# A change to a kernel

A Trainium2 kernel in raw Bass. Each change is traced through the code before it is run; then its result is given, and at the end why.

## The inputs

The reference program's inputs, by name, type and shape:

~~~text
x: float32 [64, 64, 256]
cond_1024: float32 [64, 256]
L0_cond_Wx: float32 [256, 1024]
L0_cond_Wh: float32 [256, 1024]
L0_cond_b: float32 [1024]
L0_ffn_w_gate: float32 [768, 256]
L0_ffn_w_up: float32 [768, 256]
L0_ffn_w_down: float32 [256, 768]
L1_cond_Wx: float32 [256, 256]
L1_cond_Wh: float32 [256, 256]
L1_cond_b: float32 [256]
L1_ffn_router_w: float32 [256, 8]
L1_ffn_router_b: float32 [8]
L1_ffn_sw1: float32 [256, 512]
L1_ffn_sb1: float32 [512]
L1_ffn_sw2: float32 [512, 256]
L1_ffn_sb2: float32 [256]
L1_ffn_rw1: float32 [8, 256, 512]
L1_ffn_rb1: float32 [8, 512]
L1_ffn_rw2: float32 [8, 512, 256]
L1_ffn_rb2: float32 [8, 256]
~~~

## The kernel

This version passes the check below. Parts that the changes do not touch are left out, as marked.

~~~python
from contextlib import ExitStack
import concourse.bass as bass
from concourse import mybir
ALU = mybir.AluOpType
ACT = mybir.ActivationFunctionType
AX = mybir.AxisListType
F32 = mybir.dt.float32
F16 = mybir.dt.float16
I16 = mybir.dt.int16
U16 = mybir.dt.uint16
I32 = mybir.dt.int32
U32 = mybir.dt.uint32
ds = bass.ds
P = 128
N = 64
T = 64
D = 256
KD = D // P
SC = KD * N
TILES = T // 2
GATES = 4 * D
I0 = 768
IT = I0 // P
H1 = 512
HT = H1 // P
E = 8
SLOTS = E + 1
SUPERS = 8
# ... lines 29 to 33 left out
BLOCK = 1024
# ... lines 35 to 39 left out
WS = 256.0
# ... lines 41 to 44 left out
REGION = T * N
TOP_K = 2
HALVES = 2
UROWS = HALVES * P
UNITS = T * N * TOP_K // UROWS + E
# ... lines 50 to 54 left out
NOWHERE = 1.0e6
K_DST, K_LANE, K_BASE, K_UNIT = 0, TILES, TILES + HALVES, TILES + HALVES + E
K_COLS = K_UNIT + UNITS
def mixed_layers(nc, a, rows_dram, pairs_dram, out):
    with ExitStack() as ctx:
        def sb(name, shape, dt):
            return ctx.enter_context(nc.sbuf_tensor(name, shape, dt))
        def sem(name):
            return ctx.enter_context(nc.semaphore(name))
        ps = ctx.enter_context(nc.psum_tensor("ps", [P, 8, 512], F32))
# ... lines 65 to 67 left out
        xh = sb("xh", [P, T * SC], F16)
        xl = sb("xl", [P, T * SC], F16)
# ... lines 70 to 74 left out
        rx_l = sb("rx_l", [P, KD * D], F16)
        rh_h = sb("rh_h", [P, KD * D], F16)
        rh_l = sb("rh_l", [P, KD * D], F16)
        tmp = sb("tmp", [P, 4096], F32)
        ident = sb("ident", [P, P], F32)
        ones_row = sb("ones_row", [1, P], F32)
        cstate = sb("cstate", [P, 2 * SC], F32)
        r0 = sb("r0", [P, 2, SC], F16)
        sel1 = sb("sel1", [2 * BIAS_SLOTS1, SC], F16)
        braw1 = sb("braw1", [2 * BIAS_SLOTS1, P], F32)
        bhi1 = sb("bhi1", [2 * BIAS_SLOTS1, P], F16)
# ... lines 86 to 109 stand in the diff
        ones16 = sb("ones16", [P, P], F16)
        chosen = sb("chosen", [P, 4, E], F16)
# ... lines 112 to 126 stand in the diff
        wx_l = part(1024, 1024).bitcast(F16)
        wh_h = part(2048, 1024).bitcast(F16)
        wh_l = part(3072, 1024).bitcast(F16)
        wn = part(4096, PIECES * D).rearrange("p (q c) -> p q c", c=D)
        wx_raw = part(8704, 2048)
        wh_raw = part(10752, 2048)
        rx_raw = part(12800, 512)
        rh_raw = part(13312, 512)
        gc = part(13824, 4 * SC)
        og = part(14336, SC)
        cell = gc[:, 3 * SC:4 * SC]
# ... lines 138 to 153 left out
        EXP = 4096
        H1_AT = SLOTS * EXP
        def h1(part_, ht):
            at = H1_AT + part_ * 2048 + ht * 512
            return big16[:, at:at + 512]
# ... lines 159 to 162 left out
        empty32 = empty.bitcast(F32)
        spare = wt_l[:, :, :].rearrange("p q c -> p (q c)").bitcast(F32)[:, 512:]
        count = spare[:, 0:6 * E].rearrange("p (i e) -> p i e", e=E)
        place = spare[:, 48:48 + 4 * E].rearrange("p (t e) -> p t e", e=E)
        place_j = spare[:, 80:80 + 4 * TOP_K * E].rearrange("p (t j e) -> p t j e", j=TOP_K, e=E)
        tiles_i = spare[:, 144:144 + E].bitcast(I32)
# ... lines 169 to 174 stand in the diff
                for u in range(RING)]
        XT = 2 * KD * UROWS
        xrt = [xl[:, u * XT:(u + 1) * XT] for u in range(2)]
        H = HT * UROWS
        h1r = [xl[:, 2 * XT + 2 * u * H:2 * XT + 2 * (u + 1) * H] for u in range(2)]
        hfr = [tmp[:, 2048 + u * H:2048 + (u + 1) * H] for u in range(2)]
        yr = [tmp[:, u * HALVES * D:(u + 1) * HALVES * D] for u in range(RING)]
        reached = tmp[:, 3072:3072 + UNITS * E].rearrange("p (i e) -> p i e", e=E)
        pairs = big[:, 0:SUPERS * 2048].rearrange("p (s t c) -> p s t c", s=SUPERS, t=4)
        block_v = big[:, :].rearrange("p (b c) -> p b c", c=BLOCK)
        d_x0, d_x1, d_cond, d_wx, d_wh, d_b, d_ffn, d_rnn, d_moe_small, d_out = (
            sem(s) for s in ("d_x0", "d_x1", "d_cond", "d_wx", "d_wh", "d_b", "d_ffn", "d_rnn", "d_moe_small", "d_out"))
        d_stage = [sem("d_stage1"), sem("d_stage2")]
        const_step = sem("const_step")
        cond_t = sem("cond_t")
        prep_v = sem("prep_v")
        h_hi = sem("h_hi")
# ... lines 192 to 216 left out
        d_super = [sem(f"d_super{i}") for i in range(SUPERS)]
        placed_sum, row_ps, row_copied, row_tail, row_idx, filled = (
            sem(s) for s in ("placed_sum", "row_ps", "row_copied", "row_tail", "row_idx", "filled"))
        table, rows_go, result_go = sem("table"), sem("rows_go"), sem("result_go")
# ... lines 221 to 224 left out
        summed = sem("summed")
        up1, gelu, split_hi, split_lo, down1, added = (
            sem(s) for s in ("up1", "gelu", "split_hi", "split_lo", "down1", "added"))
        route, route_step, route_z, route_e, w9_done, w9_tr, w9t_done, route_c, carried = (
            sem(s) for s in ("route", "route_step", "route_z", "route_e", "w9_done", "w9_tr", "w9t_done", "route_c", "carried"))
        CONSTS = 9
# ... lines 231 to 237 stand in the diff
        def col(c):
            return sc[:, c:c + 1]
        def w0_parts():
            for hi, lo, raw, scale in ((wx_h, wx_l, wx_raw, WS), (wh_h, wh_l, wh_raw, WS / 2)):
                hv, lv, rv = (v.rearrange("p (k c) -> p k c", k=KD) for v in (hi, lo, raw))
                for c0, c1, f in ((0, 3 * D, 0.5), (3 * D, 4 * D, 1.0)):
                    yield hv[:, :, c0:c1], lv[:, :, c0:c1], rv[:, :, c0:c1], scale * f
# ... lines 245 to 247 left out
        def _(sp):
            sp.dma_start(cond_n[:, :], a["cond_1024"]).then_inc(d_cond, 16)
            first = TILES // 8
            for j0, j1, s in ((0, first, d_x0), (first, TILES, d_x1)):
                for tt in range(2):
                    sp.dma_start(xn[tt * N:(tt + 1) * N, j0:j1, :],
                                 x_dram.rearrange("n (j tt) d -> tt n j d", tt=2)[tt, :, j0:j1, :]).then_inc(s, 16)
                if j0 == 0:
# ... lines 256 to 260 left out
                    for half in range(2):
                        at = half * BIAS_SLOTS0
                        sp.dma_start(braw0[at:at + 4, :], b0[0:4, :]).then_inc(d_b, 16)
                        sp.dma_start(braw0[at + 4:at + 6, :], b0[6:8, :]).then_inc(d_b, 16)
                        sp.dma_start(braw0[at + 6:at + 8, :], b0[4:6, :]).then_inc(d_b, 16)
                        at = half * BIAS_SLOTS1
                        sp.dma_start(braw1[at:at + BIAS_SLOTS1, :], b1).then_inc(d_b, 16)
            sp.dma_start(wn[:, 0:IT, :], a["L0_ffn_w_gate"].rearrange("(q p) c -> p q c", p=P)).then_inc(d_ffn, 16)
            sp.dma_start(wn[:, IT:2 * IT, :], a["L0_ffn_w_up"].rearrange("(q p) c -> p q c", p=P)).then_inc(d_ffn, 16)
            sp.dma_start(wn[:, 2 * IT:3 * IT, :].rearrange("p (o s) c -> p o (s c)", o=KD),
                         a["L0_ffn_w_down"].rearrange("(o p) c -> p o c", p=P)).then_inc(d_ffn, 16)
            for dst, name in ((rx_raw, "L1_cond_Wx"), (rh_raw, "L1_cond_Wh")):
                sp.dma_start(dst.rearrange("p (k c) -> p k c", k=KD),
                             a[name].rearrange("(k p) c -> p k c", p=P)).then_inc(d_rnn, 16)
            sp.dma_start(wr_raw[:, :].rearrange("p (k c) -> p k c", k=KD),
                         a["L1_ffn_router_w"].rearrange("(k p) c -> p k c", p=P)).then_inc(d_rnn, 16)
            sp.dma_start(rb_all[:, :], a["L1_ffn_router_b"].rearrange("(a e) -> a e", a=1).broadcast_to([P, E])).then_inc(d_rnn, 16)
# ... lines 278 to 285 stand in the diff
            st2 = stage[:, 1, :].rearrange("p (k c) -> p k c", k=HT)
            sp.wait_ge(o_lo, BLOCKS)
            for q in range(SLOTS):
                e = (q + E) % SLOTS
                s1 = w1_v[:, e] if e < E else a["L1_ffn_sw1"].rearrange("(k p) c -> p k c", p=P)
                s2 = w2_v[:, e] if e < E else a["L1_ffn_sw2"].rearrange("(k p) c -> p k c", p=P)
                for m, (dst, src) in enumerate(((st1, s1), (st2, s2))):
                    if q:
                        sp.wait_ge(e_lo, 2 * q + m - 1)
                    sp.dma_start(dst, src).then_inc(d_stage[m], 16)
            sp.wait_ge(d_rows, 16 * (TOP_K * TILES + 1))
            sp.wait_ge(table, TABLE_STEPS)
# ... lines 298 to 301 left out
            def refill(g, u):
                sp.wait_ge(u_dst, RING * g + u - RING + 1)
                load(RING * g + u, u)
            for i in range(E):
                sp.wait_ge(d_fill[i], 16 * HALVES)
# ... lines 307 to 313 left out
            sp.wait_ge(u_down, UNITS)
            sp.wait_ge(u_y, UNITS)
            for u in range(RING):
                sp.wait_ge(u_out[u], 16 * HALVES * (UNITS // RING))
            for s in range(SUPERS):
                for tt in range(2):
                    sp.dma_start(pairs[tt * N:(tt + 1) * N, s, :, :],
                                 pairs_dram.rearrange("(n j tt two) d -> tt n j (two d)", tt=2, two=2, n=N)[
                                     tt, :, 4 * s:4 * s + 4, :]).then_inc(d_super[s], 16)
            for s in range(SUPERS):
                sp.wait_ge(summed, 2 * s + 2)
                for tt in range(2):
                    sp.dma_start(out_dram.rearrange("n (j tt) d -> tt n j d", tt=2)[tt, :, 4 * s:4 * s + 4, :],
                                 xn[tt * N:(tt + 1) * N, 4 * s:4 * s + 4, :]).then_inc(d_out, 16)
            sp.wait_ge(d_out, 16 * 2 * SUPERS)
        @block.gpsimd
        def _(pool):
            n = 0
            def step(ins):
                nonlocal n
                n += 1
                ins.then_inc(const_step, 1)
# ... lines 336 to 362 left out
            pool.memset(empty32[:, DST_AT:DST_AT + SLOTS], NOWHERE).then_inc(empty_made, 1)
            pool.memset(rows32[:, :, DST_AT + E:DST_AT + SLOTS], NOWHERE).then_inc(empty_made, 1)
            pool.wait_ge(empty_made, 3)
            pool.dma_start(rows_dram.rearrange("(a p) c -> p a c", p=P)[:, E * REGION // P:, :],
                           empty.bitcast(I16).unsqueeze(1).broadcast_to([P, DUMMY * HALVES, ROW])).then_inc(d_rows, 16)
            def to_rows(src, index, done):
                pool.indirect_dma_start(rows_dram[:, :], bass.IndirectOffsetOnAxis(index, 0), src, None,
                                        bounds_check=E * REGION - 1, oob_is_err=False).then_inc(done, 16)
            with pool.Fori(0, SUPERS) as s:
# ... lines 372 to 374 left out
                pool.sem_inc(rows_go, 1)
# ... lines 376 to 378 left out
            pool.wait_ge(filled, HALVES)
# ... lines 380 to 382 left out
            with pool.Fori(0, UNITS // RING) as g:
                for u in range(RING):
                    pool.wait_ge(u_y, RING * g + u + 1)
                    pool.wait_ge(u_dst, RING * g + u + 1)
                    pool.sem_inc(result_go, 1)
                    for h in range(HALVES):
                        at = HALVES * u + h
# ... lines 390 to 393 left out
        def _(pe):
# ... lines 395 to 406 left out
            def x_part(u, slot, wait):
# ... lines 408 to 410 left out
                pe.matmul(ps[:, 2 + u, 0:2 * N], brow0, sel0[:, 6 * N:8 * N], start=True, stop=False,
                          skip_group_check=True)
# ... lines 413 to 454 left out
            pe.wait_ge(prep_v, PREP_X)
            x_part(0, 0, 1)
            pe.wait_ge(prep_v, PREP0)
# ... lines 458 to 463 left out
            def spread(n):
                pe.wait_ge(m_col, n + 1)
                pe.transpose(ps[0:1, 7, 0:P], colmax[:, n:n + 1], ident[:, :]).then_inc(m_row, 1)
# ... lines 467 to 500 left out
            def down_products(cc, j, it):
                pieces = slice(2 * IT + it // 2, 2 * IT + it // 2 + I0 // D + 1, I0 // D)
                cols = slice((it % 2) * P, (it % 2 + 1) * P)
                for h in range(2):
                    for w, x in ((wt_h, 0), (wt_l, 0), (wt_h, 1)):
                        at = (IT * cc + it) * 2 * BLOCK + x * BLOCK + (2 * j + h) * P
# ... lines 507 to 510 left out
            def x2_transpose(n, j, first):
# ... lines 512 to 514 left out
                for part_, v in enumerate((x2h[j], x2l[j])):
                    for k in range(KD):
                        for h in range(2):
                            at = part_ * 512 + k * 2 * P + h * P
# ... lines 519 to 521 left out
            def down_turn(cc, first):
                for j in range(4):
# ... lines 524 to 530 left out
                    x2_transpose(n - 4, j, first)
            pe.wait_ge(const_step, CONSTS)
            pe.wait_ge(pair_free_a, 3 + 2 * BLOCKS)
            for it in range(IT):
                pe.wait_ge(o_lo, it + 1)
                for j in range(4):
                    mm = down_products(0, j, it)
                    if it == IT - 1:
                        mm.then_inc(down, 1)
# ... lines 540 to 546 stand in the diff
                if not first:
                    pe.wait_ge(r_hi, t)
                pe.matmul(ps[:, 6, 0:SC], brow1[:, :], sel1[:, :], start=True, stop=False, skip_group_check=True)
                def products(wh, wl, hi, lo, last):
                    for low in (0, 1):
                        for o in range(KD):
                            for k in range(KD):
                                cols = slice(k * D + o * P, k * D + (o + 1) * P)
                                for w in ((wh,) if low else (wh, wl)):
                                    mm = pe.matmul(ps[:, 6, o * N:(o + 1) * N], w[:, cols], (lo if low else hi)(k),
                                                   start=False, stop=last and low == 1, skip_group_check=True)
                    return mm
                def at(v, when):
# ... lines 560 to 573 left out
            with pe.Fori(4, SUPER_T) as t:
                rnn_step(t)
            pe.wait_ge(x2_out, PAIRS)
            def superchunk(c, with_rnn):
                def rnn(r):
                    if with_rnn:
# ... lines 580 to 597 stand in the diff
                        pe.wait_ge(row_copied, 2 * c + ht + 1)
                    n = 0
                    for k in range(KD):
                        for low, x in ((0, 0), (1, 0), (0, 1)):
# ... lines 602 to 607 stand in the diff
                pe.wait_ge(gelu, 4 * c + 4 + 2)
                for tt in range(5):
                    o = ps[:, 7, 64 + tt * E:64 + (tt + 1) * E]
                    if tt < 4:
                        mm = pe.matmul(o, tri16[:, :], chosen[:, tt, :], start=tt == 0, stop=tt == 0, skip_group_check=True)
                    for before_ in range(tt):
                        mm = pe.matmul(o, ones16[:, :], chosen[:, before_, :], start=False, stop=before_ == tt - 1,
                                       skip_group_check=True)
                mm.then_inc(placed_sum, 1)
                for b in range(2):
                    for t2 in range(2):
                        for part_, v in enumerate((xh, xl)):
                            for k in range(KD):
                                at = t2 * 512 + part_ * D + k * P
                                mm = pe.transpose(ps[:, b, :].bitcast(F16)[:, at:at + P], tokens(v, 2 * b + t2, k),
# ... lines 623 to 636 stand in the diff
                            at = E * EXP + 2048 + wp * 1024 + ht * D
                            pe.matmul(o, h1(hp, ht)[:, tt * P:(tt + 1) * P], big16[:, at:at + D],
                                      start=n == 0 and tt % 2 == 0, stop=False, skip_group_check=True)
# ... lines 640 to 646 stand in the diff
                    if tt < 3:
                        rnn(5 + tt)
            pe.wait_ge(r_hi, SUPER_T)
            pe.wait_ge(r_lo, SUPER_T)
            pe.wait_ge(b1_ready, 1)
            pe.wait_ge(const_step, CONSTS)
            pe.wait_ge(e_lo, 2)
            with pe.Fori(0, SUPERS - 1) as c:
# ... lines 655 to 657 left out
            pe.wait_ge(e_lo, 2 * SLOTS)
            pe.wait_ge(table, TABLE_STEPS)
            pe.wait_ge(row_copied, 2 + 2 * SUPERS)
            pe.wait_ge(gelu, 4 + 4 * SUPERS)
            pe.wait_ge(added, 2 * SUPERS + 1)
            def expert(i):
                return pe.value_load(unit_i[0:1, 0, ds(i, 1)], min_val=0, max_val=E)
            def unit_transpose(i, g, u):
# ... lines 666 to 668 left out
                for part_ in range(2):
                    for k in range(KD):
                        for h in range(HALVES):
                            at = ((part_ * KD + k) * HALVES + h) * P
# ... lines 673 to 675 left out
            def unit_up(i, u, e):
                pe.wait_ge(u_xt, i + 1)
                for ht in range(HT):
                    if ht % 2 == 0 and not (isinstance(i, int) and i < 2):
                        pe.wait_ge(u_gelu, 2 * i - 3 + ht // 2)
                    n = 0
                    for k in range(KD):
                        for low, x in ((0, 0), (1, 0), (0, 1)):
                            at = (x * KD + k) * UROWS
                            mm = pe.matmul(ps[:, 2 * (u % 2) + ht // 2, (ht % 2) * UROWS:(ht % 2 + 1) * UROWS],
                                           big16[:, ds(e * EXP + low * 1024 + k * H1 + ht * P, P)],
                                           xrt[u % 2][:, at:at + UROWS], start=n == 0 and ht % 2 == 0, stop=n == 5,
                                           skip_group_check=True)
# ... lines 689 to 691 left out
            def unit_down(i, u, e):
# ... lines 693 to 696 left out
                for ht in range(HT):
                    for hp, wp in ((0, 0), (0, 1), (1, 0)):
                        for h in range(HALVES):
                            at = hp * H + ht * UROWS + h * P
# ... lines 701 to 724 left out
        def _(act):
            act.sem_inc(pair_free_a, 3)
            act.sem_inc(gelu, 4)
            act.sem_inc(row_copied, 2)
            def x_high(n, slot):
                act.wait_ge(x_tr, n)
                act.activation(xt[:, slot, 0, :], ps[:, 4 + slot, 0:KD * P], ACT.Copy).then_inc(xt_hi, 1)
            def lstm_step(t, u):
                act.wait_ge(ifg_done, t + 1)
                act.activation(gc[:, 0:6 * N], ps[:, u, 0:6 * N], ACT.Tanh, scale=1 / WS).then_inc(ifg_tanh, 1)
                act.wait_ge(o_done, t + 1)
                act.activation(og, ps[:, 2 + u, 0:2 * N], ACT.Tanh, scale=1 / WS).then_inc(o_tanh, 1)
                act.wait_ge(c_done, t + 1)
                act.activation(tc, cell, ACT.Tanh, scale=0.5).then_inc(c_tanh, 1)
            def lstm_turn(i, w, last):
# ... lines 740 to 745 left out
                if w is not None:
                    act.wait_ge(w_tr, w + 1)
                    act.activation(wt_h[:, ds(2 * w, 2), :], ps[:, 6, :].rearrange("p (q c) -> p q c", q=2), ACT.Copy,
                                   scale=WS).then_inc(wt_hi_done, 1)
# ... lines 750 to 773 left out
            act.wait_ge(prep_v, PREP1)
# ... lines 775 to 810 left out
            def x2_transposed(n, j):
                act.wait_ge(x2_tr, n + 1)
                for part_, v in enumerate((xh, xl)):
                    ins = act.activation(v[:, :].rearrange("p (k c) -> p k c", k=KD)[:, :, ds(2 * n * P, 2 * P)],
                                         ps[:, 4 + j % 2, :].bitcast(F16)[:, part_ * 512:(part_ + 1) * 512].rearrange(
                                             "p (k c) -> p k c", k=KD), ACT.Copy)
                ins.then_inc(x2_out, 1)
# ... lines 818 to 833 left out
            act.activation(b1_t[:, :], ps[:, 7, 0:SLOTS * HT], ACT.Copy).then_inc(b1_ready, 1)
            act.wait_ge(b1_ready, 1)
            def rnn_tanh(t):
                act.wait_ge(r_sum, t + 1)
                act.activation(hr[:, :], ps[:, 6, 0:SC], ACT.Tanh, scale=1 / WS).then_inc(r_tanh, 1)
# ... lines 839 to 849 left out
            def superchunk(c, with_rnn):
# ... lines 851 to 855 left out
                for ht in range(HT):
                    act.wait_ge(up1, 4 * c + ht + 1)
                    act.wait_ge(split_lo, 4 * c + ht + 1)
                    act.activation(hf[ht % 2], ps[:, ht, :], ACT.Gelu, scale=1 / WS,
                                   bias=b1_t[:, HT * E + ht:HT * E + ht + 1]).then_inc(gelu, 1)
# ... lines 861 to 878 left out
            act.wait_ge(table, TABLE_STEPS)
            act.wait_ge(split_lo, 2 + 4 * SUPERS)
            def unit_xt(i, u):
# ... lines 882 to 884 left out
                act.activation(xrt[u % 2], ps[:, 4 + u % 2, :].bitcast(F16), ACT.Copy).then_inc(u_xt, 1)
            def unit_gelu(i, u):
                e = act.value_load(unit_i[0:1, 0, ds(i, 1)], min_val=0, max_val=E)
                for b in range(2):
# ... lines 889 to 891 left out
                    for ht in (2 * b, 2 * b + 1):
                        ins = act.activation(hfr[u % 2][:, ht * UROWS:(ht + 1) * UROWS],
                                             ps[:, 2 * (u % 2) + b, (ht % 2) * UROWS:(ht % 2 + 1) * UROWS], ACT.Gelu,
                                             scale=1 / WS, bias=b1_t[:, ds(HT * e + ht, 1)])
                    ins.then_inc(u_gelu, 1)
# ... lines 897 to 911 left out
        def _(dve):
            dve.sem_inc(pair_free_v, 3)
            dve.sem_inc(gated, 2)
            dve.sem_inc(prod, 2)
            dve.sem_inc(split_lo, 2)
            dve.sem_inc(added, 1)
            dve.sem_inc(w9t_done, 1)
            n_prep = 0
            def prep(ins):
                nonlocal n_prep
                n_prep += 1
                ins.then_inc(prep_v, 1)
            def split(hi, lo, src, scale):
                prep(dve.tensor_scalar(hi, src, scale, None, ALU.mult))
                dve.wait_ge(prep_v, n_prep)
# ... lines 927 to 929 left out
            def selector(sel, neg, slots, scales):
# ... lines 931 to 935 left out
                dve.wait_ge(prep_v, n_prep)
# ... lines 937 to 945 left out
            dve.scalar_tensor_tensor(out=hb[:, 0, 1, :], in0=c0, scalar=2.0, in1=hb[:, 0, 0, :],
                                     op0=ALU.mult, op1=ALU.subtract).then_inc(h_lo, 1)
            def x_low(n, slot):
                dve.wait_ge(xt_hi, n)
                dve.tensor_tensor(xt[:, slot, 1, :], ps[:, 4 + slot, 0:KD * P], xt[:, slot, 0, :],
                                  ALU.subtract).then_inc(xt_lo, 1)
            split(r0[:, 0, :], r0[:, 1, :], c0, 1.0)
            def bias(bh, br, raw, neg):
                prep(dve.tensor_copy(bh[:, :], raw[:, :]))
                dve.wait_ge(prep_v, n_prep)
                prep(dve.scalar_tensor_tensor(out=br[:, :], in0=bh[:, :], scalar=neg[:, 0:1], in1=raw[:, :],
                                              op0=ALU.mult, op1=ALU.add))
            for i, (hi, lo, raw, scale) in enumerate(w0_parts()):
                dve.wait_ge(w0_hi, i + 1)
                prep(dve.scalar_tensor_tensor(out=lo, in0=raw, scalar=scale, in1=hi, op0=ALU.mult, op1=ALU.subtract))
                if i == 1:
                    dve.wait_ge(d_b, 16 * 8)
                    dve.wait_ge(prep_v, 10)
# ... lines 964 to 968 left out
            def lstm_step(t, u):
                dve.wait_ge(ifg_tanh, t + 1)
                dve.scalar_tensor_tensor(out=igfc, in0=gc[:, 0:2 * SC], scalar=1.0, in1=gc[:, 2 * SC:4 * SC],
                                         op0=ALU.add, op1=ALU.mult).then_inc(igfc_done, 1)
                dve.wait_ge(igfc_done, t + 1)
                dve.scalar_tensor_tensor(out=cell, in0=igfc[:, SC:2 * SC], scalar=0.5, in1=igfc[:, 0:SC],
                                         op0=ALU.mult, op1=ALU.add).then_inc(c_done, 1)
# ... lines 976 to 978 left out
                dve.scalar_tensor_tensor(out=hi, in0=og, scalar=1.0, in1=tc,
                                         op0=ALU.add, op1=ALU.mult).then_inc(h_hi, 1)
                dve.scalar_tensor_tensor(out=h, in0=og, scalar=1.0, in1=tc,
                                         op0=ALU.add, op1=ALU.mult).then_inc(hs_done, 1)
                dve.wait_ge(hs_done, t + 1)
                dve.wait_ge(h_hi, t + 2)
                dve.tensor_tensor(hb[:, 1 - u, 1, :], h, hi, ALU.subtract).then_inc(h_lo, 1)
                dve.tensor_reduce(maxes[:, 0, ds(t, 1)], h, AX.X, ALU.max, apply_absolute_value=True).then_inc(hmax_done, 1)
            def lstm_turn(i, w, last):
# ... lines 988 to 990 left out
                for r in range(4):
# ... lines 992 to 1001 left out
                    if r == 1 and w is not None:
                        dve.wait_ge(wq_step, 5 * w + 3)
                        dve.tensor_tensor(w16.rearrange("p (b c) -> p b c", c=WBLK), raw,
                                          i16.unsqueeze(2).broadcast_to([P, 16, WBLK]), ALU.mult).then_inc(wq_step, 1)
                    if r == 2:
                        if not last:
                            x_low(2 * i + 3, 0)
                        if w is not None:
                            dve.wait_ge(wq_step, 5 * w + 4)
                            dve.tensor_tensor(wd.rearrange("p (b c) -> p b c", c=WBLK),
                                              w16.rearrange("p (b c) -> p b c", c=WBLK),
                                              s16.unsqueeze(2).broadcast_to([P, 16, WBLK]), ALU.mult).then_inc(wq_step, 1)
                if w is not None:
                    dve.wait_ge(wt_hi_done, w + 1)
                    dve.scalar_tensor_tensor(out=wt_l[:, ds(2 * w, 2), :],
                                             in0=ps[:, 6, :].rearrange("p (q c) -> p q c", q=2), scalar=WS,
                                             in1=wt_h[:, ds(2 * w, 2), :], op0=ALU.mult,
                                             op1=ALU.subtract).then_inc(wt_lo_done, 1)
# ... lines 1020 to 1026 left out
            def greatest(n, row, cols):
                dve.tensor_reduce(colmax[:, n:n + 1], maxes[:, row, 0:cols], AX.X, ALU.max).then_inc(m_col, 1)
                dve.wait_ge(m_row, n + 1)
                dve.tensor_reduce(top[:, n:n + 1], ps[0:1, 7, 0:P], AX.X, ALU.max).then_inc(m_top, 1)
# ... lines 1031 to 1033 left out
            def mstep(ins):
                nonlocal n_step
                n_step += 1
                ins.then_inc(m_step, 1)
# ... lines 1038 to 1044 left out
            assert n_step == 4
            for c in range(8):
                dve.wait_ge(xq_int, c + 1)
                hi, lo = (v[:, :, 8 * c:8 * c + 8, :].rearrange("p k t n -> p t k n") for v in (xh_v, xl_v))
                q = qb[c % 2].rearrange("p (t k n) -> p t k n", k=KD, n=N)
                dve.tensor_copy(hi, q).then_inc(xq_hi, 1)
                dve.wait_ge(xq_hi, c + 1)
                dve.tensor_tensor(lo, q, hi, ALU.subtract).then_inc(xq_lo, 1)
            dve.wait_ge(d_rnn, 64)
            split(rx_h[:, :], rx_l[:, :], rx_raw, WS)
# ... lines 1055 to 1062 stand in the diff
            def blk(p):
                return big[:, ds(p * BLOCK, BLOCK)]
            def abs_max(out_, in_):
                return dve.tensor_reduce(out_, in_, AX.X, ALU.max, apply_absolute_value=True)
            with dve.Fori(0, CH) as cc:
                for it in range(IT):
# ... lines 1069 to 1118 left out
            def o_split(p, it):
# ... lines 1120 to 1124 left out
                dve.tensor_tensor(lo, qb[it % 2], hi, ALU.subtract).then_inc(o_lo, 1)
            def down_turn(cc, first, last):
                for j in range(4):
# ... lines 1128 to 1130 left out
                    dve.scalar_tensor_tensor(out=tiles, in0=ps[:, j, :], scalar=col(C_OUT), in1=tiles,
                                             op0=ALU.mult, op1=ALU.add).then_inc(x2_new, 1)
                    dve.wait_ge(x2_hi, n + 1)
                    dve.tensor_tensor(x2l[j], tiles, x2h[j], ALU.subtract).then_inc(x2_lo, 1)
# ... lines 1135 to 1143 left out
            def rnn_split(t):
# ... lines 1145 to 1149 left out
                dve.tensor_tensor(lo, new, hi, ALU.subtract).then_inc(r_lo, 1)
            def expert_low(q, e, m):
                dve.wait_ge(e_hi, 2 * q + m + 1)
                at = e * EXP + m * 2048
                dve.scalar_tensor_tensor(out=big16[:, ds(at + 1024, 1024)], in0=stage[:, m, :], scalar=WS,
                                         in1=big16[:, ds(at, 1024)], op0=ALU.mult,
                                         op1=ALU.subtract).then_inc(e_lo, 1)
# ... lines 1157 to 1164 left out
            dve.tensor_copy(carry[:, 0, :], consts[:, K_BASE:K_BASE + E]).then_inc(carried, 1)
            def over_e(v):
                return v.unsqueeze(2).broadcast_to([P, 4, E])
            def superchunk(c, with_rnn):
                k = 0
                def link(ins):
                    nonlocal k
                    k += 1
                    ins.then_inc(route_step, 1)
                    dve.wait_ge(route_step, ROUTE_STEPS * c + k)
# ... lines 1175 to 1177 left out
                def hidden(ht):
                    dve.wait_ge(gelu, 4 + 4 * c + ht + 1)
                    dve.tensor_copy(h1(0, ht), hf[ht % 2]).then_inc(split_hi, 1)
                    dve.wait_ge(split_hi, 4 * c + ht + 1)
                    dve.tensor_tensor(h1(1, ht), hf[ht % 2], h1(0, ht), ALU.subtract).then_inc(split_lo, 1)
                lv = ps[:, 7, 0:4 * E].rearrange("p (t e) -> p t e", e=E)
                dve.wait_ge(route, c + 1)
# ... lines 1185 to 1188 left out
                dve.tensor_tensor(zz[:, :, :], lg[:, :, :], over_e(mrow[:, 0:4]), ALU.subtract).then_inc(route_z, 1)
# ... lines 1190 to 1195 left out
                for tt in range(4):
                    last = dve.tensor_tensor(cmp_a[:, tt, :, :], cmp_a[:, tt, :, :], before[:, :, :], ALU.mult)
# ... lines 1198 to 1201 left out
                link(dve.tensor_reduce(rank[:, :, :], cmp_b[:, :, :, :], AX.X, ALU.add))
                dve.tensor_scalar(chosen[:, :, :], rank[:, :, :], float(TOP_K), None, ALU.is_lt).then_inc(route_c, 1)
                dve.wait_ge(route_e, c + 1)
                link(dve.tensor_reduce(mrow[:, 4:8], ee[:, :, :], AX.X, ALU.add))
                link(dve.reciprocal(mrow[:, 8:12], mrow[:, 4:8]))
                link(dve.tensor_scalar(mrow[:, 12:16], mrow[:, 8:12], 1 / WS, None, ALU.mult))
                hidden(2)
                rnn(2)
# ... lines 1210 to 1216 stand in the diff
                dve.tensor_tensor(rows32[:, :, DST_AT:DST_AT + E], rank[:, :, :],
                                  over_e(consts[:, ds(K_DST + 4 * c, 4)]), ALU.add).then_inc(row_tail, 1)
                hidden(3)
                rnn(3)
                dve.wait_ge(placed_sum, c + 1)
                dve.wait_ge(carried, c + 1)
                link(dve.tensor_tensor(place[:, :, :], ps[:, 7, 64:64 + 4 * E].rearrange("p (t e) -> p t e", e=E),
                                       carry[:, 0, :].unsqueeze(1).broadcast_to([P, 4, E]), ALU.add))
                link(dve.tensor_tensor(carry[:, 1, :], ps[:, 7, 64 + 4 * E:64 + 5 * E], carry[:, 0, :], ALU.add))
                dve.tensor_copy(carry[:, 0, :], carry[:, 1, :]).then_inc(carried, 1)
                link(dve.scalar_tensor_tensor(out=place_j[:, :, 0, :], in0=rank[:, :, :], scalar=0.0, in1=place[:, :, :],
                                              op0=ALU.is_equal, op1=ALU.mult))
                link(dve.scalar_tensor_tensor(out=place_j[:, :, 1, :], in0=rank[:, :, :], scalar=1.0, in1=place[:, :, :],
                                              op0=ALU.is_equal, op1=ALU.mult))
                link(dve.tensor_reduce(place[:, :, 0:TOP_K], place_j[:, :, :, :], AX.X, ALU.add))
# ... lines 1232 to 1241 stand in the diff
                    dve.scalar_tensor_tensor(out=tiles, in0=ps[:, 4 + b, :], scalar=1 / WS, in1=tiles,
                                             op0=ALU.mult, op1=ALU.add).then_inc(added, 1)
                rnn(6)
                add_shared(0)
                rnn(7)
                if with_rnn:
                    expert_low(c + EARLY_FILLS, c + EARLY_FILLS - 1, 1)
                add_shared(1)
# ... lines 1250 to 1294 stand in the diff
                    cols = slice(b * 512, (b + 1) * 512)
                    dve.wait_ge(u_gelu, n + 1)
                    if b == 0 and not (isinstance(i, int) and i < 2):
                        dve.wait_ge(u_down, i - 1)
                    hi, lo = h1r[u % 2][:, 0:H][:, cols], h1r[u % 2][:, H:2 * H][:, cols]
                    dve.tensor_copy(hi, hfr[u % 2][:, cols]).then_inc(u_hi, 1)
                    dve.wait_ge(u_hi, n + 1)
                    dve.tensor_tensor(lo, hfr[u % 2][:, cols], hi, ALU.subtract).then_inc(u_lo, 1)
            def unit_result(i, g, u):
                e = dve.value_load(unit_i[0:1, 0, ds(i, 1)], min_val=0, max_val=E)
                dve.wait_ge(u_down, i + 1)
                if not (isinstance(g, int) and g == 0):
                    dve.wait_ge(u_out[u], 16 * HALVES * g)
                for h in range(HALVES):
                    ins = dve.tensor_scalar(yr[u][:, h * D:(h + 1) * D], ps[:, 6 + u % 2, h * D:(h + 1) * D],
                                            xr32[u][:, h, ds(W_AT + e, 1)], None, ALU.mult)
                ins.then_inc(u_y, 1)
# ... lines 1312 to 1324 left out
            for s in range(SUPERS):
                dve.wait_ge(d_super[s], 32)
                for j in range(TOP_K):
                    tiles = xn[:, 4 * s:4 * s + 4, :]
                    dve.tensor_tensor(tiles, tiles, pairs[:, s, :, j * D:(j + 1) * D], ALU.add).then_inc(summed, 1)
# ... lines 1330 to 1333 left out
def kernel(**inputs):
# ... lines 1335 to 1340 left out
    for name in _INS:
        v = _np.ascontiguousarray(inputs[name])
        arrays[f"in_{name}"] = v
        args[name] = nc.dram_tensor(f"in_{name}", v.shape, _mybir.dt.from_np(v.dtype), kind="ExternalInput").ap()
# ... lines 1345 to 1351 left out
    args["consts"] = nc.dram_tensor("consts", k.shape, F32, kind="ExternalInput").ap()
# ... lines 1353 to 1358 left out
~~~

## The check

Each version is built for the chip and then run in the instruction-level simulator with its race detector on. The run must end, and the outputs must be finite and agree with the reference within bounds. A version can fail by a data race, a semaphore race, a deadlock, NaN or inf, wrong values, a read of memory that it has not written, or a refusal by the build. The simulator fills memory that was never written with NaN and refuses most reads of bytes that still belong to an earlier tile.

## Change 1, to the kernel above

~~~diff
--- before.py
+++ after.py
@@ -86,24 +86,22 @@
         brow1 = sb("brow1", [2 * BIAS_SLOTS1, P], F16)
         nlow0 = sb("nlow0", [2 * BIAS_SLOTS0, 1], F32)
         nlow1 = sb("nlow1", [2 * BIAS_SLOTS1, 1], F32)
+        nlow2 = sb("nlow2", [3 * SLOTS, 1], F32)
         wr_raw = sb("wr_raw", [P, KD * E], F32)
         wr_h = sb("wr_h", [P, KD * E], F16)
         wr_l = sb("wr_l", [P, KD * E], F16)
         rb_all = sb("rb_all", [P, E], F32)
         b1_n = sb("b1_n", [SLOTS * HT, P], F32)
         b1_t = sb("b1_t", [P, SLOTS * HT], F32)
-        b2_all = sb("b2_all", [SLOTS, D], F32)
+        b2_raw = sb("b2_raw", [3 * SLOTS, D], F32)
+        b2_x = sb("b2_x", [3 * SLOTS, D], F16)
         maxes = sb("maxes", [P, 4, 64], F32)
         colmax = sb("colmax", [P, 8], F32)
         top = sb("top", [1, 8], F32)
         sc = sb("sc", [P, 24], F32)
         blk_s = sb("blk_s", [P, 3, 16], F32)
-        lg = sb("lg", [P, 4, E], F32)
-        zz = sb("zz", [P, 4, E], F32)
-        ee = sb("ee", [P, 4, E], F32)
         mrow = sb("mrow", [P, 16], F32)
         before = sb("before", [P, E, E], F32)
-        rank = sb("rank", [P, 4, E], F32)
         consts = sb("shape_consts", [P, K_COLS], F32)
         ident16 = sb("ident16", [P, P], F16)
         tri16 = sb("tri16", [P, P], F16)
@@ -112,15 +110,17 @@
         carry = sb("carry", [P, 2, E], F32)
         row_j = sb("row_j", [P, 4, TOP_K], U32)
         w9 = sb("w9", [P, 4, SLOTS], F32)
-        hr = sb("hr", [P, SC], F32)
+        w9x = sb("w9x", [P, 4, 3 * SLOTS], F16)
         cond_n = tmp[0:N, 0:D]
         sel0 = tmp[0:2 * BIAS_SLOTS0, 256:512].bitcast(F16)
         braw0 = tmp[0:2 * BIAS_SLOTS0, 512:640]
         bhi0 = tmp[0:2 * BIAS_SLOTS0, 640:704].bitcast(F16)
         brow0 = tmp[0:2 * BIAS_SLOTS0, 704:768].bitcast(F16)
-        w9t = tmp[0:SLOTS, 3072:3584]
+        w9t = tmp[0:3 * SLOTS, 3072:3328].bitcast(F16)
         cmp_a = tmp[:, 3584:3840].rearrange("p (t e j) -> p t e j", e=E, j=E)
         cmp_b = tmp[:, 3840:4096].rearrange("p (t e j) -> p t e j", e=E, j=E)
+        hr = cstate[:, SC:2 * SC]
+        b2_hi = cstate[0:3 * SLOTS, 0:D // 2].bitcast(F16)
         def part(start, cols):
             return big[:, start:start + cols]
         wx_h = part(0, 1024).bitcast(F16)
@@ -169,6 +169,7 @@
         fill_i = spare[:, 152:152 + HALVES * E].bitcast(U32)
         dst_i = spare[:, 176:176 + HALVES * RING].bitcast(U32)
         unit_f = spare[:, 192:192 + 2 * UNITS].rearrange("p (i u) -> p i u", i=2)
+        lg, zz, ee, rank = (spare[:, at:at + 4 * E].rearrange("p (t e) -> p t e", e=E) for at in range(384, 512, 4 * E))
         unit_i = spare[:, 512:512 + 2 * UNITS].bitcast(I32).rearrange("p (i u) -> p i u", i=2)
         xr = [xh[:, u * HALVES * ROW:(u + 1) * HALVES * ROW].rearrange("p (h c) -> p h c", h=HALVES) for u in range(RING)]
         xr32 = [xh[:, u * HALVES * ROW:(u + 1) * HALVES * ROW].bitcast(F32).rearrange("p (h c) -> p h c", h=HALVES)
@@ -231,7 +232,7 @@
         PREP_X = 17
         PREP0 = 21
         PREP1 = PREP0 + 6
-        ROUTE_STEPS = 18
+        ROUTE_STEPS = 19
         TABLE_STEPS = 17
         (C_SH, C_IH, C_U, C_SG, C_IG, C_SGH, C_SG16, C_S2, C_F2, C_SU, C_ISU, C_FU, C_S3, C_F3, C_OUT,
          C_T1, C_T2, C_T3, C_T4, C_R) = range(20)
@@ -278,8 +279,10 @@
             sp.dma_start(consts[:, :], a["consts"]).then_inc(d_const, 16)
             sp.dma_start(b1_n[0:E * HT, :], a["L1_ffn_rb1"].rearrange("e (h c) -> (e h) c", c=P)).then_inc(d_moe_small, 16)
             sp.dma_start(b1_n[E * HT:SLOTS * HT, :], a["L1_ffn_sb1"].rearrange("(h c) -> h c", c=P)).then_inc(d_moe_small, 16)
-            sp.dma_start(b2_all[0:E, :], a["L1_ffn_rb2"]).then_inc(d_moe_small, 16)
-            sp.dma_start(b2_all[E:SLOTS, :], a["L1_ffn_sb2"].rearrange("(a c) -> a c", a=1)).then_inc(d_moe_small, 16)
+            for g in range(0, 3 * SLOTS, SLOTS):
+                sp.dma_start(b2_raw[g:g + E, :], a["L1_ffn_rb2"]).then_inc(d_moe_small, 16)
+                sp.dma_start(b2_raw[g + E:g + SLOTS, :], a["L1_ffn_sb2"].rearrange("(a c) -> a c", a=1)
+                             ).then_inc(d_moe_small, 16)
             w1_v = a["L1_ffn_rw1"].rearrange("e (k p) c -> p e k c", p=P)
             w2_v = a["L1_ffn_rw2"].rearrange("e (k p) c -> p e k c", p=P)
             st1 = stage[:, 0, :].rearrange("p (k c) -> p k c", k=KD)
@@ -540,7 +543,7 @@
             down_turn(1, True)
             with pe.Fori(2, CH) as cc:
                 down_turn(cc, False)
-            pe.wait_ge(d_moe_small, 64)
+            pe.wait_ge(d_moe_small, 16 * 8)
             pe.transpose(ps[:, 7, 0:SLOTS * HT], b1_n[:, :], ident[0:SLOTS * HT, 0:SLOTS * HT]).then_inc(b1_tr, 1)
             pe.wait_ge(x2_out, SUPER_T // 4)
             def rnn_step(t, first=False):
@@ -580,18 +583,18 @@
                         rnn_step(SUPER_T * c + SUPER_T + r)
                 def tokens(v, tt, k):
                     return v[:, ds(k * T * N + (SUPER_T * c + 2 * tt) * N, P)]
-                pe.wait_ge(added, 2 * c + 1)
+                def router():
+                    for tt in range(4):
+                        n = 0
+                        for k in range(KD):
+                            for w, v in ((wr_h, xh), (wr_l, xh), (wr_h, xl)):
+                                yield pe.matmul(ps[:, 7, tt * E:(tt + 1) * E], tokens(v, tt, k),
+                                                w[:, k * E:(k + 1) * E], start=n == 0 and tt == 0, stop=n == 5,
+                                                skip_group_check=True)
+                                n += 1
                 pe.wait_ge(w9t_done, c + 1)
-                for tt in range(4):
-                    n = 0
-                    for k in range(KD):
-                        for w, v in ((wr_h, xh), (wr_l, xh), (wr_h, xl)):
-                            mm = pe.matmul(ps[:, 7, tt * E:(tt + 1) * E], tokens(v, tt, k),
-                                           w[:, k * E:(k + 1) * E], start=n == 0 and tt == 0, stop=n == 5,
-                                           skip_group_check=True)
-                            n += 1
-                mm.then_inc(route, 1)
                 rhs = [v[:, :, ds(SUPER_T * c, SUPER_T), :] for v in (xh_v, xl_v)]
+                routing = router()
                 for ht in range(HT):
                     pe.wait_ge(gelu, 4 * c + ht + 1)
                     if ht < 2:
@@ -602,6 +605,11 @@
                             at = E * EXP + low * 1024 + k * H1 + ht * P
                             mm = pe.matmul(ps[:, ht, :], big16[:, at:at + P], rhs[x][:, k, :, :], start=n == 0, stop=n == 5)
                             n += 1
+                            if ht == 0:
+                                for _ in range(4):
+                                    last = next(routing)
+                    if ht == 0:
+                        last.then_inc(route, 1)
                     mm.then_inc(up1, 1)
                     rnn(ht)
                 pe.wait_ge(route_c, c + 1)
@@ -623,14 +631,16 @@
                                                   ident16[:, :])
                     mm.then_inc(row_ps, 1)
                 rnn(4)
-                pe.wait_ge(w9_done, c + 1)
+                pe.wait_ge(w9_done, 2 * c + 2)
                 pe.wait_ge(row_idx, c + 1)
                 for tt in range(4):
-                    mm = pe.transpose(ps[0:SLOTS, 7, tt * P:(tt + 1) * P], w9[:, tt, :], ident[:, :])
+                    mm = pe.transpose(ps[0:3 * SLOTS, 7, 256:512].bitcast(F16)[:, tt * P:(tt + 1) * P], w9x[:, tt, :],
+                                      ident16[:, :])
                 mm.then_inc(w9_tr, 1)
                 pe.wait_ge(split_lo, 2 + 4 * c + 4)
                 for tt in range(4):
                     b, o = tt // 2, ps[:, 4 + tt // 2, (tt % 2) * D:(tt % 2 + 1) * D]
+                    pe.wait_ge(added, 2 * c + 1)
                     n = 0
                     for ht in range(HT):
                         for hp, wp in ((0, 0), (0, 1), (1, 0)):
@@ -640,7 +650,7 @@
                             n += 1
                     if tt == 0:
                         pe.wait_ge(w9t_done, c + 2)
-                    mm = pe.matmul(o, w9t[:, tt * P:(tt + 1) * P], b2_all[:, :], start=False, stop=True,
+                    mm = pe.matmul(o, w9t[:, tt * P:(tt + 1) * P], b2_x[:, :], start=False, stop=True,
                                    skip_group_check=True)
                     if tt % 2:
                         mm.then_inc(down1, 1)
@@ -1055,8 +1065,14 @@
             split(rh_h[:, :], rh_l[:, :], rh_raw, WS)
             split(wr_h[:, :], wr_l[:, :], wr_raw[:, :], WS)
             assert n_prep == PREP1
-            dve.wait_ge(d_moe_small, 64)
-            prep(dve.tensor_scalar(b2_all[:, :], b2_all[:, :], WS, None, ALU.mult))
+            dve.wait_ge(d_moe_small, 16 * 8)
+            prep(dve.tensor_copy(b2_hi[:, :], b2_raw[:, :]))
+            prep(dve.tensor_reduce(nlow2[:, :], ident[0:3 * SLOTS, 2 * SLOTS:3 * SLOTS], AX.X, ALU.add))
+            dve.wait_ge(prep_v, n_prep)
+            prep(dve.tensor_scalar(nlow2[:, :], nlow2[:, :], -1.0, None, ALU.mult))
+            dve.wait_ge(prep_v, n_prep)
+            prep(dve.scalar_tensor_tensor(out=b2_x[:, :], in0=b2_hi[:, :], scalar=nlow2[:, 0:1], in1=b2_raw[:, :],
+                                          op0=ALU.mult, op1=ALU.add))
             prep(dve.memset(w9[:, :, E:SLOTS], 1 / WS))
             def pair(it):
                 return ps[:, 2 * (it % 3):2 * (it % 3) + 2, :].rearrange("p b c -> p (b c)")
@@ -1210,7 +1226,10 @@
                 link(dve.tensor_tensor(ee[:, :, :], ee[:, :, :], over_e(mrow[:, 12:16]), ALU.mult))
                 link(dve.scalar_tensor_tensor(out=w9[:, :, 0:E], in0=rank[:, :, :], scalar=float(TOP_K), in1=ee[:, :, :],
                                               op0=ALU.is_lt, op1=ALU.mult))
-                dve.sem_inc(w9_done, 1)
+                link(dve.tensor_scalar(w9x[:, :, 0:SLOTS], w9[:, :, :], WS * WS, None, ALU.mult))
+                dve.tensor_copy(w9x[:, :, 2 * SLOTS:3 * SLOTS], w9x[:, :, 0:SLOTS]).then_inc(w9_done, 1)
+                dve.scalar_tensor_tensor(out=w9x[:, :, SLOTS:2 * SLOTS], in0=w9[:, :, :], scalar=WS * WS,
+                                         in1=w9x[:, :, 0:SLOTS], op0=ALU.mult, op1=ALU.subtract).then_inc(w9_done, 1)
                 dve.wait_ge(d_rows, 16 + 128 * c)
                 dve.wait_ge(empty_made, 3)
                 dve.tensor_copy(rows32[:, :, W_AT:W_AT + SLOTS], w9[:, :, :]).then_inc(row_tail, 1)
@@ -1232,10 +1251,12 @@
                 dve.tensor_copy(row_j[:, :, :], place[:, :, 0:TOP_K]).then_inc(row_idx, 1)
                 rnn(4)
                 dve.wait_ge(w9_tr, c + 1)
-                dve.tensor_scalar(w9t[:, :], ps[0:SLOTS, 7, :], WS, None, ALU.mult).then_inc(w9t_done, 1)
+                dve.tensor_copy(w9t, ps[0:3 * SLOTS, 7, 256:512].bitcast(F16)).then_inc(w9t_done, 1)
                 rnn(5)
                 if with_rnn:
                     expert_low(c + EARLY_FILLS, c + EARLY_FILLS - 1, 0)
+                if not with_rnn:
+                    unit_table()
                 def add_shared(b):
                     dve.wait_ge(down1, 2 * c + b + 1)
                     tiles = xn[:, ds(4 * c + 2 * b, 2), :].rearrange("p t c -> p (t c)")
@@ -1250,45 +1271,46 @@
                 k += 1
                 dve.sem_inc(route_step, 1)
                 assert k == ROUTE_STEPS, k
+            def unit_table():
+                k = 0
+                def row(ins):
+                    nonlocal k
+                    k += 1
+                    ins.then_inc(table, 1)
+                    dve.wait_ge(table, k)
+                cnt, till, lim, over, first, end = (count[:, i, :] for i in range(6))
+                unit = consts[:, K_UNIT:K_UNIT + UNITS]
+                dve.wait_ge(carried, SUPERS + 1)
+                dve.wait_ge(w9_tr, SUPERS)
+                row(dve.tensor_tensor(cnt, carry[:, 0, :], consts[:, K_BASE:K_BASE + E], ALU.subtract))
+                row(dve.tensor_scalar(tiles_i[:, :], cnt, 1 / UROWS, (UROWS / 2 - 0.5) / UROWS, ALU.mult, ALU.add))
+                row(dve.tensor_copy(first, tiles_i[:, :]))
+                row(dve.tensor_scalar(till, first, 1.0, None, ALU.max))
+                row(dve.scalar_tensor_tensor(out=lim, in0=till, scalar=float(UROWS), in1=cnt, op0=ALU.mult, op1=ALU.subtract))
+                for h in range(HALVES):
+                    lane = consts[:, K_LANE + h:K_LANE + h + 1]
+                    row(dve.tensor_scalar(over, lim, lane, NOWHERE, ALU.is_le, ALU.mult))
+                    dve.scalar_tensor_tensor(out=fill_i[:, h * E:(h + 1) * E], in0=carry[:, 0, :], scalar=lane, in1=over,
+                                             op0=ALU.add, op1=ALU.add).then_inc(filled, 1)
+                    dve.wait_ge(filled, h + 1)
+                square = cmp_a[:, 0, :, :]
+                row(dve.tensor_tensor(square, before[:, :, :], till.unsqueeze(1).broadcast_to([P, E, E]), ALU.mult))
+                row(dve.tensor_reduce(first, square, AX.X, ALU.add))
+                row(dve.tensor_tensor(end, first, till, ALU.add))
+                row(dve.tensor_tensor(reached, unit.unsqueeze(2).broadcast_to([P, UNITS, E]),
+                                      end.unsqueeze(1).broadcast_to([P, UNITS, E]), ALU.is_ge))
+                row(dve.tensor_reduce(unit_f[:, 0, :], reached, AX.X, ALU.add))
+                row(dve.tensor_tensor(reached, reached, till.unsqueeze(1).broadcast_to([P, UNITS, E]), ALU.mult))
+                row(dve.tensor_reduce(unit_f[:, 1, :], reached, AX.X, ALU.add))
+                row(dve.tensor_copy(unit_i[:, 0, :], unit_f[:, 0, :]))
+                row(dve.scalar_tensor_tensor(out=unit_f[:, 0, :], in0=unit_f[:, 0, :], scalar=REGION / UROWS, in1=unit,
+                                             op0=ALU.mult, op1=ALU.add))
+                row(dve.tensor_tensor(unit_i[:, 1, :], unit_f[:, 0, :], unit_f[:, 1, :], ALU.subtract))
+                assert k == TABLE_STEPS, k
             dve.wait_ge(x2_out, PAIRS)
             with dve.Fori(0, SUPERS - 1) as c:
                 superchunk(c, True)
             superchunk(SUPERS - 1, False)
-            k = 0
-            def row(ins):
-                nonlocal k
-                k += 1
-                ins.then_inc(table, 1)
-                dve.wait_ge(table, k)
-            cnt, till, lim, over, first, end = (count[:, i, :] for i in range(6))
-            unit = consts[:, K_UNIT:K_UNIT + UNITS]
-            dve.wait_ge(carried, SUPERS + 1)
-            dve.wait_ge(w9_tr, SUPERS)
-            row(dve.tensor_tensor(cnt, carry[:, 0, :], consts[:, K_BASE:K_BASE + E], ALU.subtract))
-            row(dve.tensor_scalar(tiles_i[:, :], cnt, 1 / UROWS, (UROWS / 2 - 0.5) / UROWS, ALU.mult, ALU.add))
-            row(dve.tensor_copy(first, tiles_i[:, :]))
-            row(dve.tensor_scalar(till, first, 1.0, None, ALU.max))
-            row(dve.scalar_tensor_tensor(out=lim, in0=till, scalar=float(UROWS), in1=cnt, op0=ALU.mult, op1=ALU.subtract))
-            for h in range(HALVES):
-                lane = consts[:, K_LANE + h:K_LANE + h + 1]
-                row(dve.tensor_scalar(over, lim, lane, NOWHERE, ALU.is_le, ALU.mult))
-                dve.scalar_tensor_tensor(out=fill_i[:, h * E:(h + 1) * E], in0=carry[:, 0, :], scalar=lane, in1=over,
-                                         op0=ALU.add, op1=ALU.add).then_inc(filled, 1)
-                dve.wait_ge(filled, h + 1)
-            square = cmp_a[:, 0, :, :]
-            row(dve.tensor_tensor(square, before[:, :, :], till.unsqueeze(1).broadcast_to([P, E, E]), ALU.mult))
-            row(dve.tensor_reduce(first, square, AX.X, ALU.add))
-            row(dve.tensor_tensor(end, first, till, ALU.add))
-            row(dve.tensor_tensor(reached, unit.unsqueeze(2).broadcast_to([P, UNITS, E]),
-                                  end.unsqueeze(1).broadcast_to([P, UNITS, E]), ALU.is_ge))
-            row(dve.tensor_reduce(unit_f[:, 0, :], reached, AX.X, ALU.add))
-            row(dve.tensor_tensor(reached, reached, till.unsqueeze(1).broadcast_to([P, UNITS, E]), ALU.mult))
-            row(dve.tensor_reduce(unit_f[:, 1, :], reached, AX.X, ALU.add))
-            row(dve.tensor_copy(unit_i[:, 0, :], unit_f[:, 0, :]))
-            row(dve.scalar_tensor_tensor(out=unit_f[:, 0, :], in0=unit_f[:, 0, :], scalar=REGION / UROWS, in1=unit,
-                                         op0=ALU.mult, op1=ALU.add))
-            row(dve.tensor_tensor(unit_i[:, 1, :], unit_f[:, 0, :], unit_f[:, 1, :], ALU.subtract))
-            assert k == TABLE_STEPS, k
             def unit_split(i, u):
                 for b in range(2):
                     n = 2 * i + b
~~~

### Trace

1. Hunks in order.
- Allocations: adds `nlow2`, `b2_raw`, `b2_x` and `w9x`. Removes `b2_all`, `hr`, `lg`, `zz`, `ee` and `rank` as separate tensors.
- Views: `w9t` becomes `tmp[0:27, 3072:3328]` as F16. `hr` and `b2_hi` become views of `cstate`. `lg, zz, ee, rank` become views of `spare` at 384 to 512.
- `ROUTE_STEPS` goes from 18 to 19.
- SP: six bias loads into `b2_raw`. `d_moe_small` waits become 16 * 8.
- PE: router matmuls are interleaved with the `ht == 0` up products, and the wait on `added` moves down to the down products. The w9 transpose uses F16 into bank 7 columns 256:512, with `w9_done` at 2c+2.
- DVE: new `b2_x` preparation, new `w9x` split, and a copy into `w9t`. The table code becomes `unit_table()`, called in the last superchunk after `rnn(5)` and before `add_shared`.

2. Bias loads. Are 128 counts really posted? `b1_n` takes two DMAs. The loop g = 0, 9, 18 issues two each, which is six. The total is 8 DMAs and 128. Rows g..g+8 cover all 27 rows of `b2_raw` before the DVE wait. Closed by that count.

3. `b2_x`. `ident[0:27, 18:27]` summed over the free axis gives 1 on partitions 18 to 26 and 0 below; it is negated after a `prep_v` wait. Groups 0 and 1 of `b2_x` are the F16 rounding of raw, and group 2 is raw minus hi. `w9x` holds hi, lo, hi. The sum is hi·bhi + lo·bhi + hi·blo, with scale WS² in `w9x`. The old scale was WS from `w9t` times WS from `b2_all`, the same. The values agree.

4. `w9x` order. The first write goes through `link`, whose wait on `route_step` precedes the two readers, so the Vector read-after-write that the Trainium skill's VectorE page calls unsafe without a semaphore is covered. The two later writes each increment `w9_done`: c=0 gives 2, c=3 gives 8, c=7 gives 16, matching 2c+2. The one extra `link` per trip matches 19. On the next trip, the earlier `dve.wait_ge(w9_tr, c + 1)` has already ordered PE's reads of `w9x`. Closed.

5. Router interleave. `router()` yields 4 × 6 = 24 matmuls. At `ht == 0` there are 2 × 3 = 6 up products, each drawing 4, so 24 are drawn and `last.then_inc(route, 1)` sits on the final one. One `start` at tt=0, n=0 clears bank 7, and later groups use disjoint columns, the idiom the Trainium skill's PSUM page permits. Bank 7 was freed by `w9t_done >= c + 1`, seeded with 1. Closed.

6. Moved `added` wait. Which banks did it guard? `add_shared` reads banks 4 and 5. Each trip adds 2 to the seed 1, so 2c+1 means trip c-1 has read both. The wait now stands before each down matmul, the writers of banks 4 and 5. The row transposes write banks 0 and 1, which remain behind lines on `gelu`. Closed for those printed writers.

7. w9 transposes. Each output is 27 × 128 F16, in four adjacent even unit-step runs in bank 7 bytes 1024 to 2047, dtype equal to the input. The skill's PSUM page says such a transpose clears the bank's bits, but the place sums were consumed before `row_idx`, for which PE waits. Closed.

8. Moved views. `lg` to `rank` occupy spare 384:512. `unit_f` takes 192:272 and `unit_i` 512:592, so there is no overlap. `wt_l` is no longer read as weights after `dve.wait_ge(x2_out, PAIRS)`. `hr` takes `cstate` columns 128:256 and `b2_hi` takes 0:128, disjoint. Earlier users of `cstate` are on lines left out, so nothing is decided against it there.

9. `unit_table()` name and order. It is defined before the calls of `superchunk`, and its `k` is its own. `carried` reaches SUPERS + 1 = 9 by c=7 (seed 1 plus 8), and `w9_tr` reaches 8, both met inside trip 7. No deadlock.

10. What does the early call overwrite? UROWS is 256, so UNITS = 64·64·2/256 + 8 = 40. `reached = tmp[:, 3072:3072+320]` is columns 3072:3392 on all partitions. `w9t` is columns 3072:3328 of partitions 0 to 26. All of `w9t` lies inside `reached`.

11. Is PE done with `w9t` when `reached` is first written? At c = 7 DVE runs `dve.tensor_copy(w9t, ...).then_inc(w9t_done, 1)`, raising it to 9. `rnn(5)` carries no step in that trip, and `unit_table()` follows at once. PE waits `w9t_done >= 9` at tt=0, and then reads `w9t` with `pe.matmul(o, w9t[:, tt * P:(tt + 1) * P], b2_x[:, :], ...)` for tt = 0 to 3, with 12 expert products between each. DVE, from the copy to `row(dve.tensor_tensor(reached, ...))`, waits on `carried`, `w9_tr`, `table` and `filled` only. `table` and `filled` are raised by DVE itself; `w9_tr` is raised by PE before the reads of `w9t`.

12. Could another wait order it? The signal after the `w9t` reads is `down1` (tt = 1 and 3). DVE waits for it in `add_shared(b)`, now after `unit_table()`. Before the change the table followed `add_shared(1)`, whose wait `down1 >= 16` came after every read. That cover is gone. `reached` is written three times (is_ge, the multiply, in place) with nothing tying it to PE. For trips 0 to 6 `unit_table()` is not called, so the failure is confined to c = 7.

13. `square` uses `cmp_a`, a DVE buffer in the routing lines, and `spare` views below 384 are DVE's alone in the printed lines apart from consumers waiting on `table`; no second fault arises there.

14. Weighing. Counts, scales and PSUM uses close. The unordered pair is DVE's write of `reached` against PE's reads of `w9t` in the last superchunk, overlapping in SBUF on partitions 0 to 26. It is unordered on every schedule, so a race detector should report it; wrong shared-bias values would be only a later, timing-dependent consequence. The forecast is a data race.

Verdict before the run: it fails with a data race (chance of passing: 4 in 100).

### Result

The version failed with a data race.

~~~text
RaceCondition: Single-core race (core 0)
WRITE(tmp) without proper synchronization with prior op READ(tmp) which is PE instruction #10586, but this WRITE is only synchronized with PE instructions through #10573.
Prior Instruction I-5096 :  PE Matmult wait:S[w9t_done]>=9 out=[dt.float32@ps_set+2048:[[4096, 128], [1, 256]]] in=[dt.float16@b2_x_set:[[256, 27], [1, 256]], dt.float16@tmp_set+6144:[[8192, 27], [1, 128]]] start_tensor_calc=False stop_tensor_calc=True tile_size=(32, 128) tile_position=(0, 0) 
Current Instruction I-11063 : DVE TensorTensor wait:S[table]>=10 out=[dt.float32@tmp_set+3072:[[4096, 128], [1, 320]]] in=[dt.float32@shape_consts_set+42:[[82, 128], [1, 40], [0, 8]], dt.float32@wt_l_set+552:[[2304, 128], [0, 40], [1, 8]]] op=AluOpType.is_ge  update:S[table]++1
~~~

## Trying a fix

Steps 10 to 12 found this fault. The message's DVE `TensorTensor` at `tmp_set+3072`, 320 columns, is the first write of `reached`; PE instruction #10586 reads `w9t` at F16 offset 6144, F32 column 3072, while DVE is ordered only through #10573. A repair must separate the bytes, keeping `unit_table()` early; columns 3648:3968, DVE's own routing scratch, do so.

~~~diff
--- before.py
+++ after.py
@@ -181,5 +181,5 @@
         hfr = [tmp[:, 2048 + u * H:2048 + (u + 1) * H] for u in range(2)]
         yr = [tmp[:, u * HALVES * D:(u + 1) * HALVES * D] for u in range(RING)]
-        reached = tmp[:, 3072:3072 + UNITS * E].rearrange("p (i e) -> p i e", e=E)
+        reached = tmp[:, 3648:3648 + UNITS * E].rearrange("p (i e) -> p i e", e=E)
         pairs = big[:, 0:SUPERS * 2048].rearrange("p (s t c) -> p s t c", s=SUPERS, t=4)
         block_v = big[:, :].rearrange("p (b c) -> p b c", c=BLOCK)
~~~

`reached` leaves `w9t` at 3072:3328 and `square` at 3584:3648, and ends at 3968, inside `cmp_b`. The `rank` reduction of `cmp_b` is linked before the table. `hfr` still covers these columns, but ACT waits for `TABLE_STEPS` first. The risks are a left-out use of `cmp_a` or `cmp_b`, and a consumer of `table` that relied on its old place after the shared additions; both look small. Chance of passing: 88 in 100.

The patched version passed the check.

The pass confirms that placing `reached` at 3648:3968 removes the conflict with `w9t`, which cures the fault; the patched version was not run on a chip. It adds no wait, so the early `unit_table()` stays and nothing of the change is given up. The word "must" in the try is too strong: a DVE wait on `down1` at 16 before the first write of `reached` would order the pair as well (not run), but it would hold that part of the table behind PE's last read of `w9t`. The new columns overlap the tail of `cmp_a` and part of `cmp_b`; "DVE's own routing scratch" rests partly on left-out lines. The printed code shows no second place to mend.

## Why change 1 failed

Where two engines share scratch bytes and at least one of them writes, waits must order the conflicting accesses; here the later writer, DVE, must come after the earlier reader, PE. PE's first increment after the tt = 0 and tt = 1 reads of `w9t` is `down1`, and DVE awaits it in `add_shared`.

The old `w9t` (columns 3072 to 3583, partitions 0 to 8) overlapped `reached` too, but the table followed `add_shared(1)`, whose wait on `down1` at 16 came after every read.

The overview page of the Trainium skill calls unsynchronised access to one memory a real hazard. On a chip the table's 0/1 values could replace weights before the later bias matmuls read them (not run).

The trace in hindsight. The forecast was right. Steps 10 to 12 decided it. A false count stands in step 12: "`reached` is written three times" should be two, the `is_ge` and the multiply in place. Step 13 is imprecise where it names only consumers waiting on `table`: `fill_i` (`spare` from 152) is signalled on `filled`, for which GpSimd waits. Step 11's "`rnn(5)` carries no step in that trip" rests on the DVE `rnn` definition, which is left out; the message supports it, since a wait there on PE's later work would have covered the read. Step 8 left the earlier users of `cstate` open; the patched version keeps those views and passes, which settles that doubt for the simulator.

To carry over. When a block of work is moved earlier on one engine, list the waits it used to follow, and check the bytes of every view it touches: what it writes, no other engine may still be reading or writing, and what it reads, no other engine may still be writing, unless a remaining wait orders the two.
